# Second attention's score path: key and query operands packed into stacked partition halves, the row maximum folded into the second matmul, and the buffers around them resized

A Trainium2 kernel in raw Bass, reviewed for correctness before it was run.

## The reference

~~~python
import numpy as np
import jax
import jax.numpy as jnp
def _softmax(x, axis=-1):
    return jax.nn.softmax(x, axis=axis)
def _gelu(x):
    return jax.nn.gelu(x, approximate=True)
def _silu(x):
    return jax.nn.silu(x)
def _sigmoid(x):
    return jax.nn.sigmoid(x)
def _layernorm(x, axis=-1, eps=1e-05):
    m = jnp.mean(x, axis=axis, keepdims=True)
    v = jnp.var(x, axis=axis, keepdims=True)
    return (x - m) / jnp.sqrt(v + eps)
def _scatter_add(tgt, idx, src, axis=0):
    return tgt.at[idx].add(src)
def _segment_sum(src, seg, n):
    return jax.ops.segment_sum(src, seg, n)
kernel_name = 'mk_lm_tower_d1_tok_ids1024_r4_3caafe'
def setup_inputs(seed: int=0):
    np.random.seed(seed)
    _w = jnp.asarray
    def _rec_inputs():
        import jax
        import jax.numpy as jnp
        _rk = jax.random.key(seed)
        x = jax.random.randint(jax.random.fold_in(_rk, 1), (128, 128), 0, 12564, jnp.int32)
        return x
    x = _rec_inputs()
    def _L0_tok_setup():
        import jax, jax.numpy as jnp
        import numpy as np
        VOCAB = 50257
        D_MODEL = 256
        key = jax.random.key(seed)
        k_w, k_t = jax.random.split(key)
        weight = jax.random.truncated_normal(k_w, -3.0, 3.0, (VOCAB, D_MODEL), dtype=jnp.float32)
        token_ids = jax.random.randint(k_t, (8, 1024), 0, VOCAB)
        return {'token_ids': token_ids, 'weight': weight}
    _L0_tok_all = _L0_tok_setup()
    _L0_tok_in = {k: v for k, v in _L0_tok_all.items() if k in ('weight',)}
    del _L0_tok_all
    def _L0_attn_setup():
        import jax, jax.numpy as jnp
        import numpy as np
        B, S, D = (2, 512, 256)
        H, HD = (16, 64)
        WIN = 64
        def _band_mask(seq_len, window):
            i = jnp.arange(seq_len)[:, None]
            j = jnp.arange(seq_len)[None, :]
            return (j > i) | (j < i - window)
        key = jax.random.key(seed)
        ks = jax.random.split(key, 9)
        scale = 0.02
        x = jax.random.normal(ks[0], (B, S, D), dtype=jnp.float32)
        Wq = jax.random.normal(ks[1], (D, H * HD), dtype=jnp.float32) * scale
        Wk = jax.random.normal(ks[2], (D, H * HD), dtype=jnp.float32) * scale
        Wv = jax.random.normal(ks[3], (D, H * HD), dtype=jnp.float32) * scale
        Wo = jax.random.normal(ks[4], (H * HD, D), dtype=jnp.float32) * scale
        bq = jnp.zeros((H * HD,), jnp.float32)
        bk = jnp.zeros((H * HD,), jnp.float32)
        bv = jnp.zeros((H * HD,), jnp.float32)
        bo = jnp.zeros((D,), jnp.float32)
        return {'x': x, 'Wq': Wq, 'bq': bq, 'Wk': Wk, 'bk': bk, 'Wv': Wv, 'bv': bv, 'Wo': Wo, 'bo': bo}
    _L0_attn_all = _L0_attn_setup()
    _L0_attn_in = {k: v for k, v in _L0_attn_all.items() if k in ('Wq', 'bq', 'Wk', 'bk', 'Wv', 'bv', 'Wo', 'bo')}
    del _L0_attn_all
    def _L0_ffn_setup():
        import jax, jax.numpy as jnp
        import numpy as np
        from functools import partial
        HEADS = 16
        EPS = 1e-12
        def _l2_normalize(z):
            n = jnp.linalg.norm(z, axis=-1, keepdims=True)
            return z / jnp.maximum(n, EPS)
        key = jax.random.key(seed)
        kx, kq, kk, kv, ko, kf = jax.random.split(key, 6)
        B, S, D, L = (2, 512, 256, 256)
        scale = 0.02
        return {'x': jax.random.normal(kx, (B, S, D), dtype=jnp.float32), 'Wq': jax.random.normal(kq, (D, L), dtype=jnp.float32) * scale, 'Wk': jax.random.normal(kk, (D, L), dtype=jnp.float32) * scale, 'Wv': jax.random.normal(kv, (D, L), dtype=jnp.float32) * scale, 'Wo': jax.random.normal(ko, (L, D), dtype=jnp.float32) * scale, 'Wff': jax.random.normal(kf, (D, D), dtype=jnp.float32) * scale}
    _L0_ffn_all = _L0_ffn_setup()
    _L0_ffn_in = {k: v for k, v in _L0_ffn_all.items() if k in ('Wq', 'Wk', 'Wv', 'Wo', 'Wff')}
    del _L0_ffn_all
    return {'x': x, 'L0_tok_weight': _L0_tok_in['weight'], 'L0_attn_Wq': _L0_attn_in['Wq'], 'L0_attn_bq': _L0_attn_in['bq'], 'L0_attn_Wk': _L0_attn_in['Wk'], 'L0_attn_bk': _L0_attn_in['bk'], 'L0_attn_Wv': _L0_attn_in['Wv'], 'L0_attn_bv': _L0_attn_in['bv'], 'L0_attn_Wo': _L0_attn_in['Wo'], 'L0_attn_bo': _L0_attn_in['bo'], 'L0_ffn_Wq': _L0_ffn_in['Wq'], 'L0_ffn_Wk': _L0_ffn_in['Wk'], 'L0_ffn_Wv': _L0_ffn_in['Wv'], 'L0_ffn_Wo': _L0_ffn_in['Wo'], 'L0_ffn_Wff': _L0_ffn_in['Wff']}
def reference(x, L0_tok_weight, L0_attn_Wq, L0_attn_bq, L0_attn_Wk, L0_attn_bk, L0_attn_Wv, L0_attn_bv, L0_attn_Wo, L0_attn_bo, L0_ffn_Wq, L0_ffn_Wk, L0_ffn_Wv, L0_ffn_Wo, L0_ffn_Wff):
    import jax
    import jax.numpy as jnp
    def _L0_tok_ref(token_ids, weight):
        import jax, jax.numpy as jnp
        import numpy as np
        VOCAB = 50257
        D_MODEL = 256
        return weight[token_ids]
    def _L0_attn_ref(x, Wq, bq, Wk, bk, Wv, bv, Wo, bo):
        import jax, jax.numpy as jnp
        import numpy as np
        B, S, D = (2, 512, 256)
        H, HD = (16, 64)
        WIN = 64
        def _band_mask(seq_len, window):
            i = jnp.arange(seq_len)[:, None]
            j = jnp.arange(seq_len)[None, :]
            return (j > i) | (j < i - window)
        b, s, _ = x.shape
        q = (x @ Wq + bq).reshape(b, s, H, HD)
        k = (x @ Wk + bk).reshape(b, s, H, HD)
        v = (x @ Wv + bv).reshape(b, s, H, HD)
        scores = jnp.einsum('bihd,bjhd->bhij', q, k) / jnp.sqrt(jnp.float32(HD))
        mask = _band_mask(s, WIN)
        scores = jnp.where(mask[None, None, :, :], -jnp.inf, scores)
        attn = jax.nn.softmax(scores, axis=-1)
        out = jnp.einsum('bhij,bjhd->bihd', attn, v).reshape(b, s, H * HD)
        return out @ Wo + bo
    def _L0_ffn_ref(x, Wq, Wk, Wv, Wo, Wff):
        import jax, jax.numpy as jnp
        import numpy as np
        from functools import partial
        HEADS = 16
        EPS = 1e-12
        def _l2_normalize(z):
            n = jnp.linalg.norm(z, axis=-1, keepdims=True)
            return z / jnp.maximum(n, EPS)
        B, S, D = x.shape
        H = HEADS
        L = Wq.shape[1]
        dh = L // H
        def split_heads(t):
            return t.reshape(B, S, H, dh).transpose(0, 2, 1, 3).reshape(B * H, S, dh)
        q = split_heads(x @ Wq)
        k = split_heads(x @ Wk)
        v = split_heads(x @ Wv)
        scores = jnp.einsum('bqd,bkd->bkq', q, k) / jnp.sqrt(jnp.asarray(D, x.dtype))
        attn = jax.nn.softmax(scores, axis=-1)
        out = jnp.einsum('bkq,bkv->bqv', attn, v)
        z = out.reshape(B, H, S, dh).transpose(0, 2, 1, 3).reshape(B, S, L)
        z = z @ Wo
        z = _l2_normalize(z)
        z = z @ Wff
        z = _l2_normalize(z)
        z = jax.nn.gelu(z, approximate=False)
        return z
    h = _L0_tok_ref(x, L0_tok_weight)
    h = h + _L0_attn_ref(_layernorm(h, axis=-1), L0_attn_Wq, L0_attn_bq, L0_attn_Wk, L0_attn_bk, L0_attn_Wv, L0_attn_bv, L0_attn_Wo, L0_attn_bo)
    h = h + _L0_ffn_ref(_layernorm(h, axis=-1), L0_ffn_Wq, L0_ffn_Wk, L0_ffn_Wv, L0_ffn_Wo, L0_ffn_Wff)
    return h
_drawn_inputs = setup_inputs
def setup_inputs(seed=0):
    import zlib
    import numpy as np
    out = dict(_drawn_inputs(seed))
    spreads = {'L0_attn_bq': (0.0, 0.8),
     'L0_attn_bk': (0.0, 0.8),
     'L0_attn_bv': (0.0, 0.1),
     'L0_attn_bo': (0.0, 0.1)}
    factors = {'L0_attn_Wq': 8.0, 'L0_attn_Wk': 8.0, 'L0_ffn_Wq': 8.0, 'L0_ffn_Wk': 8.0}
    for name, (base, spread) in spreads.items():
        noise = np.random.default_rng([zlib.crc32(name.encode()), seed]).standard_normal(out[name].shape)
        drawn = base * np.exp(spread * noise) if base else spread * noise
        out[name] = jnp.asarray(drawn.astype(out[name].dtype))
    for name, factor in factors.items():
        out[name] = (out[name] * factor).astype(out[name].dtype)
    return out
~~~

## The kernel before

This version passed the check below.

Parts that the change does not touch are left out, as marked.

~~~python
import concourse.bass as bass
from concourse import mybir
from contextlib import ExitStack
F32 = mybir.dt.float32
F16 = mybir.dt.float16
BF16 = mybir.dt.bfloat16
I32 = mybir.dt.int32
ALU = mybir.AluOpType
ACT = mybir.ActivationFunctionType
AX = mybir.AxisListType
def tower_kernel(nc, tok, table, wq, bq, wk, bk, wv, bv, wo, bo, wq2, wk2, wv2, wo2, wff, out):
    P = 128
    NSEQ = out.shape[0]
    D = table.shape[1]
    DC = D // P
    H = 16
    HD = wq.shape[1] // H
    HC = wq.shape[1] // P
    G = 4
    NG = H // G
    T = 4
    U = T * NG
    NQUAD = NSEQ // T
    N = T * P
    VW = HD + 2
    DH2 = D // H
    H8 = P // DH2
    WIN = 64
    WS = 64.0
    SCALE1 = 1.0 / (HD ** 0.5) / (WS * WS)
    SCALE2 = 1.0 / (D ** 0.5) / (WS * WS)
    UNSCALE = 1.0 / (WS * WS)
    LN_EPS = 1e-5
    L2_EPS = 1e-12
    MASKED = -1e30
    V0 = U + 1
    LAST = V0 + U + 6
    PR = 2 * HC + 2 * T
    P3_JOBS = [(4 * t + 11 + e, w, t) for t in range(T) for e, w in enumerate(("x2", "qk2", "v2"))]
    XN_JOBS = [((8, 9, 10, 14)[t], "xn", t) for t in range(T)]
    LATE = 4
    P1_SLOTS = [V0 + x for x in (1, 1, 2, 4, 5, 5, 6, 8, 9, 10, 11, 12, 13, 14, 15, 16, 17, 18, 20, 21)]
    P1_JOBS = [(P1_SLOTS[j], "p1", j) for j in range(PR - LATE)]
    LATE_JOBS = [(j, "late", PR - LATE + j) for j in range(LATE)]
    T_JOBS = [(u + 5, "o", u) for u in range(U)] + [(V0 + 4 * t + 8, "z", t) for t in range(T)]
    P_JOBS = [sorted(x, key=lambda job: job[0]) for x in (LATE_JOBS + XN_JOBS + P3_JOBS + P1_JOBS, LATE_JOBS + P3_JOBS)]
    NPJ, NTJ = len(P_JOBS[False]), len(T_JOBS)
    PRO = T + PR - LATE
# ... lines 49 to 54 left out
    with ctx:
        def sb(name, shape, dt):
            return ctx.enter_context(nc.sbuf_tensor(name, shape, dt))
        def sem(name):
            return ctx.enter_context(nc.semaphore(name))
        w1_hi = sb("w1_hi", [P, 3, DC, H * HD], F16)
        w1_lo = sb("w1_lo", [P, 3, DC, H * HD], F16)
        wo_hi = sb("wo_hi", [P, HC, D], F16)
        wo_lo = sb("wo_lo", [P, HC, D], F16)
        w2_hi = sb("w2_hi", [P, 3, DC, D], F16)
        w2_lo = sb("w2_lo", [P, 3, DC, D], F16)
        wf_hi = sb("wf_hi", [P, DC, 2 * D], F16)
        wf_lo = sb("wf_lo", [P, DC, 2 * D], F16)
        bias_qk = sb("bias_qk", [P, 2, HC], F32)
        bv_col = sb("bv_col", [P, HC], F32)
        bo_row = sb("bo_row", [1, D], F32)
        c_row = sb("c_row", [1, D], F32)
        c_all = sb("c_all", [P, D], F32)
        ones_row = sb("ones_row", [1, P], F32)
        ident = sb("ident", [P, P], F32)
        ident_b = sb("ident_b", [P, P], BF16)
        band = sb("band", [P, G, P], BF16)
        pick = sb("pick", [P, G, P], BF16)
        pow_half = sb("pow_half", [P, T], F32)
        idx = sb("idx", [P, T], I32)
        rows = sb("rows", [P, T, D], F32)
        xn = sb("xn", [P, T, D], F32)
        res1 = sb("res1", [P, T, D], F32)
        h2 = sb("h2", [P, T, D], F32)
# ... lines 84 to 94 left out
        k_lo = sb("k_lo", [P, HC, N], F16)
        v_hi = sb("v_hi", [P, T, H, VW], F16)
        v_lo = sb("v_lo", [P, T, H, VW], F16)
        neg_max = sb("neg_max", [P, 2, G], BF16)
        maxT = sb("maxT", [P, 2, P], BF16)
        e_f = sb("e_f", [P, 2, G * P], F32)
        e_hi = sb("e_hi", [P, 3, G * P], F16)
        e_lo = sb("e_lo", [P, 3, G * P], F16)
        rsum = sb("rsum", [P, 2, G], F32)
        o_f = sb("o_f", [P, 2, G * HD], F32)
        oT_hi = sb("oT_hi", [P, 2, G * HD], F16)
        oT_lo = sb("oT_lo", [P, 2, G * HD], F16)
        q2_hilo = sb("q2_hilo", [P, T, 2, DC, P], F16)
        q2z = sb("q2z", [P, 2, 2, DC, H8, P], F16)
        k2_hi = sb("k2_hi", [P, T, DC, P], F16)
        k2_lo = sb("k2_lo", [P, T, DC, P], F16)
        v2 = sb("v2", [P, T, D], F32)
        f_hi = sb("f_hi", [P, 2, NG, G * P], F16)
        f_lo = sb("f_lo", [P, 2, NG, G * P], F16)
        sum2 = sb("sum2", [P, 2, H], F32)
        rsum2 = sb("rsum2", [P, 2, H], F32)
        v2n = sb("v2n", [P, D], F32)
        v2n_hi = sb("v2n_hi", [P, D], F16)
        v2n_lo = sb("v2n_lo", [P, D], F16)
        z_f = sb("z_f", [P, D], F32)
        zT_hi = sb("zT_hi", [P, D], F16)
        zT_lo = sb("zT_lo", [P, D], F16)
        z2 = x2
        square = sb("square", [P, 2, D], F32)
        ss = sb("ss", [P, 2, T], F32)
        inv = sb("inv", [P, 2, T], F32)
        y = sb("y", [P, T, D], F32)
        def flat32(x, pattern):
            return x.rearrange(pattern).bitcast(F32)
        in_q2z = flat32(q2z[:], "p b a c h n -> p (b a c h n)")
        in_qz_hi = flat32(qz_hi[:], "p c t h n -> p (c t h n)")
        in_qz_lo = flat32(qz_lo[:], "p c t h n -> p (c t h n)")
        st_w1 = [x.rearrange("p (c n) -> p c n", c=DC) for x in
                 (in_q2z[:, 0:2048], in_q2z[:, 2048:4096], flat32(k_hi[:], "p c n -> p (c n)"))]
        st_wo = flat32(k_lo[:], "p c n -> p (c n)").rearrange("p (c n) -> p c n", c=HC)
        st_w2 = [in_qz_hi[:, i * 512:(i + 1) * 512].rearrange("p (c n) -> p c n", c=DC) for i in range(3)]
        st_wo2 = in_qz_hi[:, 1536:2048].rearrange("p (c n) -> p c n", c=DC)
        st_wff, wo2T, st_wf = [in_qz_lo[:, i * 512:(i + 1) * 512].rearrange("p (c n) -> p c n", c=DC)
                               for i in range(3)]
        bank = [ctx.enter_context(nc.psum_tensor(f"bank{i}", [P, 512], F32)) for i in range(7)]
        SM, PB, ST, PV, TB, WO = bank[0], [bank[1], bank[0]], bank[2:4], bank[4], bank[5], bank[6]
        MT = ctx.enter_context(nc.psum_tensor("bank_mt", [P, 1024], BF16))
        w_in = sem("w_in")
        w_split = sem("w_split")
        w_tmp = sem("w_tmp")
        w_ps = sem("w_ps")
        w_bias = sem("w_bias")
        consts = sem("consts")
        cstep = sem("cstep")
        zeroed = sem("zeroed")
        pool_past = sem("pool_past")
        dve_past = sem("dve_past")
        sp_past = sem("sp_past")
        idx_in = sem("idx_in")
        gathered = sem("gathered")
        res1_ok = sem("res1_ok")
        ln1_st = sem("ln1_st")
        ln1_mv = sem("ln1_mv")
        ln1_eps = sem("ln1_eps")
        ln1_rs = sem("ln1_rs")
        xn_ok = sem("xn_ok")
        t_ps = sem("t_ps")
        t_hi = sem("t_hi")
# ... lines 163 to 206 left out
        out_q = out.rearrange("b s d -> s b d")
        def ge(eng, s, value):
            if not isinstance(value, int) or value > 0:
                eng.wait_ge(s, value)
# ... lines 211 to 229 left out
        NORMED_SLOT = 5
        Z_SLOT = {V0 + 4 * t + 7: t for t in range(T)}
        WF_SLOT = {V0 + 4 * t + 9: t for t in range(T)}
# ... lines 233 to 235 left out
        def _(sp):
            for i, w in enumerate((wq, wk, wv)):
                sp.dma_start(st_w1[i], w.rearrange("(c p) n -> p c n", p=P)).then_inc(w_in, 16)
            sp.dma_start(st_wo, wo.rearrange("(c p) n -> p c n", p=P)).then_inc(w_in, 16)
            for i, w in enumerate((wq2, wk2, wv2)):
                sp.dma_start(st_w2[i], w.rearrange("(c p) n -> p c n", p=P)).then_inc(w_in, 16)
            sp.dma_start(st_wo2, wo2.rearrange("(c p) n -> p c n", p=P)).then_inc(w_in, 16)
            sp.dma_start(st_wff, wff.rearrange("(c p) n -> p c n", p=P)).then_inc(w_in, 16)
            with nc.allow_non_contiguous_dma(reason="biases, once"):
                for i, b in enumerate((bq, bk)):
                    sp.dma_start(bias_qk[:, i, :], b.rearrange("(c p) -> p c", p=P)).then_inc(w_in, 16)
                sp.dma_start(bv_col[:], bv.rearrange("(c p) -> p c", p=P)).then_inc(w_in, 16)
            sp.dma_start(bo_row[:], bo.rearrange("(a n) -> a n", a=1)).then_inc(w_in, 16)
            sp.dma_start(idx[:], tok[:, 0:T]).then_inc(idx_in, 16)
            def store(n):
                sp.wait_ge(out_sum, n + 1)
                sp.sem_inc(sp_past, 1)
                sp.dma_start(out_q[:, bass.ds(n * T, T), :], y[:]).then_inc(stored, 16)
            def quad(it, first, last):
                if not last:
                    sp.wait_ge(gathered, it * (16 * T) + 16 * T)
                    sp.sem_inc(sp_past, 1)
                    sp.dma_start(idx[:], tok[:, bass.ds(it * T + T, T)]).then_inc(idx_in, 16)
                if not first:
                    store(it - 1)
                for n, (_, w, t) in enumerate(P_JOBS[last]):
                    if w == "qk2":
                        sp.wait_ge(p_lo, p_count(it, n))
                        sp.sem_inc(sp_past, 1)
                        ge(sp, s2_ps, it * U + (t - 1) * NG)
                        for h in range(H8):
                            r = slice(h * DH2, (h + 1) * DH2)
                            sp.dma_start(q2z[r, t % 2, :, :, h, :].rearrange("p a c n -> p (a c) n"),
                                         q2_hilo[r, t].rearrange("p a c n -> p (a c) n")).then_inc(q2z_in[t % 2], 16)
            quads(nc.sync, quad)
            store(NQUAD - 1)
            sp.wait_ge(stored, 16 * NQUAD)
        @block.gpsimd
        def _(pool):
            nc.gpsimd.memset(ident[:], 0.0).then_inc(cstep, 1)
            nc.gpsimd.memset(pick[:], 0.0).then_inc(cstep, 1)
            nc.gpsimd.memset(band[:], 0.0).then_inc(cstep, 1)
            pool.wait_ge(cstep, 3)
            nc.gpsimd.affine_select(out=ident[:], in_=ident[:], compare_op=ALU.not_equal, fill=1.0, base=0,
                                    pattern=[[-1, P]], channel_multiplier=1).then_inc(cstep, 1)
            nc.gpsimd.affine_select(out=pick[:], in_=pick[:], compare_op=ALU.not_equal, fill=1.0, base=0,
                                    pattern=[[-1, G], [0, P]], channel_multiplier=1).then_inc(consts, 1)
            nc.gpsimd.affine_select(out=band[:], in_=band[:], compare_op=ALU.is_ge, fill=MASKED, base=0,
                                    pattern=[[0, G], [-1, P]], channel_multiplier=1).then_inc(cstep, 1)
            pool.wait_ge(cstep, 5)
            nc.gpsimd.affine_select(out=band[:], in_=band[:], compare_op=ALU.is_ge, fill=MASKED, base=WIN,
                                    pattern=[[0, G], [1, P]], channel_multiplier=-1).then_inc(consts, 1)
            nc.gpsimd.tensor_copy(ident_b[:], ident[:]).then_inc(consts, 1)
            nc.gpsimd.memset(pow_half[:], -0.5).then_inc(consts, 1)
            nc.gpsimd.memset(maxT[:], 0.0).then_inc(consts, 1)
            nc.gpsimd.memset(ones_row[:], 1.0).then_inc(consts, 1)
            nc.gpsimd.memset(v_lo[:, :, :, HD:VW], 0.0).then_inc(consts, 1)
            nc.gpsimd.memset(v_hi[:, :, :, HD:HD + 1], 1.0).then_inc(consts, 1)
            nc.gpsimd.memset(v_hi[:, :, :, HD + 1:VW], 0.0).then_inc(consts, 1)
            def gather(n):
                pool.wait_ge(idx_in, n * 16 + 16)
# ... lines 297 to 336 left out
            def quad(it, first, last):
                for s in range(LAST):
# ... lines 339 to 372 left out
                    if 0 <= v < U:
                        t, g = v // NG, v % NG
                        pool.wait_ge(f_h, it * U + (v + 1))
                        nc.gpsimd.tensor_tensor(f_lo[:, t % 2, g], e_f[:, v % 2], f_hi[:, t % 2, g],
                                                ALU.subtract).then_inc(f_l, 1)
                    if s == V0 + 6 and not last:
                        residual(it + 1)
# ... lines 380 to 383 left out
        def _(act):
            act.wait_ge(w_in, 16 * 13)
            for i in range(3):
                nc.scalar.activation(w1_hi[:, i], st_w1[i], ACT.Copy, scale=WS).then_inc(w_tmp, 1)
            nc.scalar.activation(wo_hi[:], st_wo, ACT.Copy, scale=WS).then_inc(w_tmp, 1)
            for i in range(3):
                nc.scalar.activation(w2_hi[:, i], st_w2[i], ACT.Copy, scale=WS).then_inc(w_tmp, 1)
            nc.scalar.activation(wf_hi[:, :, 0:D], st_wo2, ACT.Copy, scale=WS).then_inc(w_tmp, 1)
            nc.scalar.activation(bias_qk[:], bias_qk[:], ACT.Copy, scale=WS).then_inc(w_bias, 1)
            act.wait_ge(w_ps, 3)
            for c in range(DC):
                nc.scalar.activation(st_wf[:, c], bank[2 + c][:, 0:D], ACT.Copy).then_inc(w_bias, 1)
            act.wait_ge(w_bias, 3)
            nc.scalar.activation(wf_hi[:, :, D:2 * D], st_wf, ACT.Copy, scale=WS).then_inc(w_tmp, 1)
            def transposed(b, w, i):
                if w in ("xn", "x2"):
                    dst = xT_hi[:, :, i * P:(i + 1) * P] if w == "xn" else x2T_hi[:]
                    nc.scalar.activation(dst, b[:, 0:D].rearrange("p (c n) -> p c n", c=DC),
                                         ACT.Copy).then_inc(p_hi, 1)
                else:
                    dst = oT_hi[:, i % 2] if w == "o" else zT_hi[:]
                    nc.scalar.activation(dst, b[:, 0:D], ACT.Copy).then_inc(t_hi, 1)
            def projected(b, j):
                if j < HC:
                    nc.scalar.activation(k_hi[:, j], b[:], ACT.Identity,
                                         bias=bias_qk[:, 1, j:j + 1]).then_inc(p_hi, 1)
                elif j < 2 * HC:
                    c = j - HC
                    for e in range(2):
                        r = slice(e * HD, (e + 1) * HD)
                        half = nc.scalar.activation(qz_hi[r, c, :, e, :], b[r, :].rearrange("p (t n) -> p t n", t=T),
                                                    ACT.Identity, bias=bias_qk[r, 0, c:c + 1])
                    half.then_inc(p_hi, 1)
                else:
                    t, e = (j - 2 * HC) // 2, j % 2
                    nc.scalar.activation(v_hi[:, t, e * 8:(e + 1) * 8, 0:HD],
                                         b[:].rearrange("p (h d) -> p h d", d=HD), ACT.Copy).then_inc(p_hi, 1)
            act.wait_ge(zeroed, 3)
            for t in range(T):
                act.wait_ge(p_ps, t + 1)
                transposed(PB[(t + 1) % 2], "xn", t)
            for j in range(PR - LATE):
                act.wait_ge(p_ps, T + j + 1)
                projected(PB[(j + 1) % 2], j)
            def gelu(n):
                act.wait_ge(y_ok, n * T + T)
                nc.scalar.activation(y[:], y[:], ACT.Gelu).then_inc(gelu_ok, 1)
            def quad(it, first, last):
                for s in range(LAST):
                    u = s - 1
                    if 0 <= u < U:
                        act.wait_ge(m_ps, it * (2 * U) + (u + 1))
                        nc.scalar.activation(maxT[0:G, u % 2], MT[0:G, 0:P], ACT.Copy).then_inc(m_sb, 1)
                    v = s - V0 - 1
                    if 0 <= v < U:
                        act.wait_ge(m_ps, it * (2 * U) + (U + v + 1))
                        nc.scalar.activation(maxT[0:G, v % 2], MT[0:G, 0:P], ACT.Copy).then_inc(m_sb, 1)
                    if s - 1 in V2N_SLOT:
                        t = V2N_SLOT[s - 1]
                        act.wait_ge(v2n_ok, it * T + (t + 1))
                        nc.scalar.activation(v2n_hi[:], v2n[:], ACT.Copy).then_inc(v2n_h, 1)
                    v = s - V0 - 2
                    if 0 <= v < U:
                        t, g = v // NG, v % NG
                        act.wait_ge(f_exp, it * U + (v + 1))
                        nc.scalar.activation(f_hi[:, t % 2, g], e_f[:, v % 2], ACT.Copy).then_inc(f_h, 1)
                    for n, w, i in t_jobs(s, "o"):
                        act.wait_ge(t_ps, t_count(it, n))
                        transposed(TB, w, i)
                    u = s - 1
                    if 0 <= u < U:
                        act.wait_ge(st_ps, it * U + (u + 1))
                        ge(act, e_l, it * U + (u - 1))
                        if u < 2:
                            ge(act, f_l, it * U)
                            ge(act, f_sum, it * U)
                        nc.scalar.activation(e_f[:, u % 2], ST[u % 2][:], ACT.Exp, scale=SCALE1).then_inc(e_exp, 1)
                    u = s - 2
                    if 0 <= u < U:
                        act.wait_ge(e_msk, it * U + (u + 1))
                        ge(act, pv_ps, it * U + (u - 2))
                        nc.scalar.activation(e_hi[:, u % 3], e_f[:, u % 2], ACT.Copy).then_inc(e_h, 1)
                    v = s - V0 - 1
                    if 0 <= v < U:
                        act.wait_ge(s2m_ps, it * U + (v + 1))
                        if v < 2:
                            act.wait_ge(e_l, it * U + U)
                        else:
                            act.wait_ge(f_l, it * U + (v - 1))
                            act.wait_ge(f_sum, it * U + (v - 1))
                        nc.scalar.activation(e_f[:, v % 2], ST[v % 2][:], ACT.Exp, scale=SCALE2).then_inc(f_exp, 1)
                    for n, w, i in t_jobs(s, "z"):
                        act.wait_ge(t_ps, t_count(it, n))
                        transposed(TB, w, i)
                    for n, w, i in p_jobs(s, last):
                        if w == "v2":
                            continue
                        act.wait_ge(p_ps, p_count(it, n))
                        b = PB[p_bank(last, n)]
                        if w in ("p1", "late"):
                            projected(b, i)
                        elif w != "qk2":
                            transposed(b, w, i)
                        else:
                            nc.scalar.activation(q2_hilo[:, i, 0].rearrange("p c n -> p (c n)"), b[:, 0:D], ACT.Copy)
                            nc.scalar.activation(k2_hi[:, i].rearrange("p c n -> p (c n)"), b[:, D:2 * D],
                                                 ACT.Copy).then_inc(p_hi, 1)
                    if s in Z_SLOT:
                        act.wait_ge(z_ps, it * T + (Z_SLOT[s] + 1))
                        nc.scalar.activation(z_f[:], PV[:, 0:D], ACT.Copy).then_inc(z_sb, 1)
                    if s in WF_SLOT:
                        t = WF_SLOT[s]
                        act.wait_ge(wf_ps, it * T + (t + 1))
                        for e in range(2):
                            nc.scalar.activation(square[:, e], WO[:, e * D:(e + 1) * D], ACT.Square,
                                                 accum_out=ss[:, e, t:t + 1]).then_inc(z2_ok, 1)
                        nc.scalar.activation(z2[:, t], WO[:, D:2 * D], ACT.Copy).then_inc(z2_ok, 1)
                    if s == NORMED_SLOT + 2 and not first:
                        gelu(it - 1)
# ... lines 503 to 505 left out
        def _(dve):
            for n, (lo, st, hi) in enumerate(
# ... lines 508 to 511 left out
                nc.vector.scalar_tensor_tensor(out=lo, in0=st, scalar=WS, in1=hi, op0=ALU.mult,
                                               op1=ALU.subtract).then_inc(w_split, 1)
            dve.wait_ge(w_ps, 1)
            for c in range(DC):
                nc.vector.tensor_copy(wo2T[:, c], bank[c][:, 0:D]).then_inc(w_split, 1)
            dve.wait_ge(w_tmp, 9)
            nc.vector.scalar_tensor_tensor(out=wf_lo[:, :, D:2 * D], in0=st_wf, scalar=WS, in1=wf_hi[:, :, D:2 * D],
                                           op0=ALU.mult, op1=ALU.subtract).then_inc(w_split, 7)
            dve.wait_ge(w_ps, 4)
            nc.vector.tensor_tensor(c_row[:], bank[4][0:1, 0:D], bo_row[:], ALU.add).then_inc(w_split, 1)
            dve.wait_ge(w_ps, 5)
            nc.vector.tensor_copy(c_all[:], bank[5][:, 0:D]).then_inc(w_bias, 2)
# ... lines 524 to 535 left out
            def ln1_apply(n, some):
                dve.wait_ge(ln1_rs, n + 1)
                for t in some:
                    nc.vector.tensor_scalar(xn[:, t], rows[:, t], mv[:, 0, t, 0:1], rstd[:, 0, t:t + 1],
                                            ALU.subtract, ALU.mult).then_inc(xn_ok, 1)
            def transposed(b, w, i):
                if w in ("xn", "x2"):
                    at = slice(i * P, (i + 1) * P)
                    lo, hi = (xT_lo[:, :, at], xT_hi[:, :, at]) if w == "xn" else (x2T_lo[:], x2T_hi[:])
                    nc.vector.tensor_tensor(lo, b[:, 0:D].rearrange("p (c n) -> p c n", c=DC), hi,
                                            ALU.subtract).then_inc(p_lo, 1)
                else:
                    lo, hi = (oT_lo[:, i % 2], oT_hi[:, i % 2]) if w == "o" else (zT_lo[:], zT_hi[:])
# ... lines 549 to 585 left out
            def quad(it, first, last):
                for s in range(LAST):
# ... lines 588 to 620 left out
                    if 0 <= u < U and u % NG == NG - 1:
                        t = u // NG
                        dve.wait_ge(ln2_rs, it * T + (t + 1))
                        nc.vector.tensor_scalar(x2[:, t], h2[:, t], mv[:, 1, t, 0:1], rstd[:, 1, t:t + 1],
                                                ALU.subtract, ALU.mult).then_inc(x2_ok, 1)
                    u = s - 6
                    if 0 <= u < U and u % NG == NG - 1:
# ... lines 628 to 642 left out
                    if s in V2N_SLOT:
                        t = V2N_SLOT[s]
                        dve.wait_ge(f_sum, it * U + (t + 1) * NG)
                        nc.vector.reciprocal(rsum2[:, t % 2], sum2[:, t % 2]).then_inc(r2_ok, 1)
                        dve.wait_ge(r2_ok, it * T + (t + 1))
# ... lines 648 to 652 left out
                    if s - 1 in V2N_SLOT:
                        t = V2N_SLOT[s - 1]
                        dve.wait_ge(v2n_h, it * T + (t + 1))
                        nc.vector.tensor_tensor(v2n_lo[:], v2n[:], v2n_hi[:], ALU.subtract).then_inc(v2n_l, 1)
                    for n, w, i in p_jobs(s, last):
                        b = PB[p_bank(last, n)]
                        if w == "v2":
                            dve.wait_ge(p_ps, p_count(it, n))
                            nc.vector.tensor_copy(v2[:, i], b[:, 0:D]).then_inc(p_lo, 1)
                            continue
                        dve.wait_ge(p_hi, p_hi_count(it, last, n))
                        if w in ("p1", "late"):
                            projected(b, i)
                        elif w != "qk2":
                            transposed(b, w, i)
                        else:
                            nc.vector.tensor_tensor(q2_hilo[:, i, 1].rearrange("p c n -> p (c n)"), b[:, 0:D],
                                                    q2_hilo[:, i, 0].rearrange("p c n -> p (c n)"), ALU.subtract)
                            nc.vector.tensor_tensor(k2_lo[:, i].rearrange("p c n -> p (c n)"), b[:, D:2 * D],
                                                    k2_hi[:, i].rearrange("p c n -> p (c n)"),
                                                    ALU.subtract).then_inc(p_lo, 1)
                    if s in (NORMED_SLOT, NORMED_SLOT + 1) and not first:
                        normed(it - 1, (0, 1) if s == NORMED_SLOT else (2, 3))
                    if s == NORMED_SLOT + 3 and not first:
                        finish(it - 1)
                    if s in (3, 4) and not last:
                        ln1(it + 1, (0, 1) if s == 3 else (2, 3))
                    if s in (6, 7) and not last:
                        ln1_apply(it + 1, (0, 1) if s == 6 else (2, 3))
            quads(nc.vector, quad)
            normed(NQUAD - 1, range(T))
            finish(NQUAD - 1)
        @block.tensor
        def _(pe):
            MM, TR = nc.tensor.matmul, nc.tensor.transpose
            def product(dst, a, b, first=True, last=True):
                n = 0
                for (ah, al), (bh, bl) in zip(a, b):
# ... lines 691 to 694 left out
                return ins
            pe.wait_ge(consts, 9)
            pe.wait_ge(cstep, 4)
            pe.wait_ge(w_in, 16 * 13)
# ... lines 699 to 703 left out
            for a in range(DC):
                for c in range(DC):
                    ins = MM(bank[2 + a][:, 0:D], wo2T[:, c, a * P:(a + 1) * P], st_wff[:, c], start=c == 0,
                             stop=c == DC - 1)
                ins.then_inc(w_ps, 1)
            for c in range(HC):
                ins = MM(bank[4][0:1, 0:D], bv_col[:, c:c + 1], st_wo[:, c], start=c == 0, stop=c == HC - 1)
            ins.then_inc(w_ps, 1)
            pe.wait_ge(w_split, 18)
            MM(bank[5][:, 0:D], ones_row[:], c_row[:], start=True, stop=True).then_inc(w_ps, 1)
            pe.wait_ge(w_bias, 5)
            pe.wait_ge(zeroed, 3)
            def cols(x, c, t):
                return x[:, c, t * P:(t + 1) * P]
            def transposed(b, src):
                for c in range(DC):
                    ins = TR(b[:, c * P:(c + 1) * P], src[:, c * P:(c + 1) * P], ident[:])
                return ins
            def projected(b, j):
                if j < 2 * HC:
                    w, c = (1, j) if j < HC else (0, j - HC)
                    m = [(w1_hi[:, w, i, c * P:(c + 1) * P], w1_lo[:, w, i, c * P:(c + 1) * P]) for i in range(DC)]
                    n = [(xT_hi[:, i], xT_lo[:, i]) for i in range(DC)]
                else:
                    t, e = (j - 2 * HC) // 2, j % 2
                    m = [(cols(xT_hi, i, t), cols(xT_lo, i, t)) for i in range(DC)]
                    n = [(w1_hi[:, 2, i, e * 512:(e + 1) * 512], w1_lo[:, 2, i, e * 512:(e + 1) * 512])
                         for i in range(DC)]
                product(b[:], m, n).then_inc(p_ps, 1)
            for t in range(T):
                pe.wait_ge(xn_ok, t + 1)
                ge(pe, p_lo, t - 1)
                transposed(PB[(t + 1) % 2], xn[:, t]).then_inc(p_ps, 1)
            pe.wait_ge(p_lo, T)
            for j in range(PR - LATE):
                ge(pe, p_lo, T + j - 1)
                projected(PB[(j + 1) % 2], j)
            def project(it, last, n, w, i):
                m = p_before(last, n)
                if m is not None:
                    pe.wait_ge(p_lo, p_count(it, m))
                elif p_bank(last, n) == 1:
                    pe.wait_ge(m_neg, it * (2 * U) + U)
                else:
                    pe.wait_ge(p_lo, it * NPJ + PRO)
                b = PB[p_bank(last, n)]
                if w in ("p1", "late"):
                    if w == "p1" and i == 0:
                        pe.wait_ge(p_lo, p_job_of(it, last, "xn", T - 1))
                    projected(b, i)
                    return
# ... lines 755 to 761 left out
                if w == "qk2":
                    pe.wait_ge(p_lo, p_job_of(it, last, "x2", i))
                    for e in range(2):
                        for c in range(DC):
# ... lines 766 to 774 left out
            def quad(it, first, last):
                for s in range(LAST):
                    u = s - 1
                    if 0 <= u < U:
                        pe.wait_ge(m_neg, it * (2 * U) + (u + 1))
                        ge(pe, m_sb, it * (2 * U) + u)
                        TR(MT[0:G, 0:P], neg_max[:, u % 2], ident_b[:]).then_inc(m_ps, 1)
                    v = s - V0 - 1
                    if 0 <= v < U:
                        pe.wait_ge(m_neg, it * (2 * U) + (U + v + 1))
                        pe.wait_ge(m_sb, it * (2 * U) + (U + v))
                        TR(MT[0:G, 0:P], neg_max[:, v % 2], ident_b[:]).then_inc(m_ps, 1)
                    if s < U:
                        t, g = s // NG, s % NG
                        if s >= 1:
                            pe.wait_ge(m_neg, it * (2 * U) + s)
                        else:
                            pe.wait_ge(p_lo, it * NPJ + PRO - 1)
                        MM(SM[:], ident_b[:], band[:].rearrange("p g n -> p (g n)"), start=True, stop=False,
                           skip_group_check=True)
                        for j in range(G):
                            c = g * 2 + j // 2
                            ins = MM(SM[:, j * P:(j + 1) * P], qz_hi[:, c, t, j % 2], cols(k_hi, c, t),
                                     start=False, stop=j == G - 1, skip_group_check=True)
                        ins.then_inc(sm_ps, 1)
                    v = s - V0
                    if 0 <= v < U:
                        t, g = v // NG, v % NG
                        c, h = g // 2, (g % 2) * G
                        if v < 2:
                            pe.wait_ge(e_exp, it * U + (U + v - 1))
                        else:
                            pe.wait_ge(f_exp, it * U + (v - 1))
                        if g == 0:
                            pe.wait_ge(q2z_in[t % 2], it * (8 * H8 * T) + 16 * H8 * (t // 2 + 1))
                        product(ST[v % 2][:], [(k2_hi[:, t, c], k2_lo[:, t, c])],
                                [(q2z[:, t % 2, 0, c, h:h + G].rearrange("p h n -> p (h n)"),
                                  q2z[:, t % 2, 1, c, h:h + G].rearrange("p h n -> p (h n)"))],
                                last=False).then_inc(s2_ps, 1)
                    for n, w, i in t_jobs(s, "o"):
                        pe.wait_ge(o_ok, it * U + (i + 1))
                        ge(pe, t_lo, t_count(it, n - 1))
                        transposed(TB, o_f[:, i % 2]).then_inc(t_ps, 1)
                    u = s - 1
                    if 0 <= u < U:
                        t, g = u // NG, u % NG
                        if u < 2:
                            ge(pe, f_exp, it * U)
                        else:
                            pe.wait_ge(e_exp, it * U + (u - 1))
                        for i in range(2):
                            c = g * 2 + i
                            product(ST[u % 2][:, i * 2 * P:(i + 1) * 2 * P],
                                    [(cols(k_hi, c, t), cols(k_lo, c, t))],
                                    [(qz_hi[:, c, t].rearrange("p h n -> p (h n)"),
                                      qz_lo[:, c, t].rearrange("p h n -> p (h n)"))], first=i == 0, last=False)
                        pe.wait_ge(m_sb, it * (2 * U) + (u + 1))
                        for j in range(G):
                            ins = MM(ST[u % 2][:, j * P:(j + 1) * P], pick[:, j], maxT[:, u % 2],
                                     start=False, stop=j == G - 1, skip_group_check=True)
                        ins.then_inc(st_ps, 1)
                    at_once = 1 if s >= V0 else 0
                    for n, w, i in p_jobs(s, last)[:at_once]:
                        project(it, last, n, w, i)
                    v = s - V0 - 1
                    if 0 <= v < U:
                        pe.wait_ge(m_sb, it * (2 * U) + (U + v + 1))
                        MM(ST[v % 2][:], maxT[:, v % 2], pick[:].rearrange("p g n -> p (g n)"), start=False,
                           stop=True, skip_group_check=True).then_inc(s2m_ps, 1)
                    for n, w, i in t_jobs(s, "z"):
                        pe.wait_ge(z_sb, it * T + (i + 1))
                        ge(pe, t_lo, t_count(it, n - 1))
                        transposed(TB, z_f[:]).then_inc(t_ps, 1)
                    u = s - 4
                    if 0 <= u < U:
                        t, g = u // NG, u % NG
                        pe.wait_ge(e_l, it * U + (u + 1))
                        if u >= 1:
                            pe.wait_ge(o_ok, it * U + u)
                        else:
# ... lines 855 to 876 left out
                    if s in Z_SLOT:
                        t = Z_SLOT[s]
                        pe.wait_ge(v2n_l, it * T + (t + 1))
                        pe.wait_ge(f_l, it * U + (t + 1) * NG)
                        if t >= 1:
                            pe.wait_ge(z_sb, it * T + t)
# ... lines 883 to 904 left out
_INS = ['L0_tok_weight', 'L0_attn_Wq', 'L0_attn_bq', 'L0_attn_Wk', 'L0_attn_bk', 'L0_attn_Wv', 'L0_attn_bv',
        'L0_attn_Wo', 'L0_attn_bo', 'L0_ffn_Wq', 'L0_ffn_Wk', 'L0_ffn_Wv', 'L0_ffn_Wo', 'L0_ffn_Wff']
def kernel(**inputs):
# ... lines 908 to 915 left out
    args = [nc.dram_tensor("in_x_dram", tok.shape, _mybir.dt.from_np(tok.dtype), kind="ExternalInput").ap()]
    for name in _INS:
        a = _np.ascontiguousarray(inputs[name])
        arrays[f"in_{name}_dram"] = a
        args.append(nc.dram_tensor(f"in_{name}_dram", a.shape, _mybir.dt.from_np(a.dtype), kind="ExternalInput").ap())
    shape = (x.shape[0], x.shape[1], inputs["L0_tok_weight"].shape[1])
    args.append(nc.dram_tensor("out_0_dram", shape, _mybir.dt.float32, kind="ExternalOutput").ap())
# ... lines 923 to 927 left out
~~~

## The change

Each head group of the second attention uses only 64 contraction rows, so the three hi/lo products plus the maximum matmul can be packed into two. The first matmul stacks the high and low halves of K (`k2_hl`) against the high half of Q placed in both partition halves. The second multiplies K-high by Q-low and adds the negated row maximum through four extra rows of `k2_hm` and constant pick rows in `q2z`. `q2_hilo` shrinks to two buffers, and `c_row` and `bo_row` move into scratch tiles, so SBUF use stays level.

~~~diff
--- before.py
+++ after.py
@@ -26,8 +26,10 @@
     DH2 = D // H
     H8 = P // DH2
     WIN = 64
     WS = 64.0
+    HALF = P // 2
+    PICK = 2.0 ** 15
     SCALE1 = 1.0 / (HD ** 0.5) / (WS * WS)
     SCALE2 = 1.0 / (D ** 0.5) / (WS * WS)
     UNSCALE = 1.0 / (WS * WS)
     LN_EPS = 1e-5
@@ -66,10 +68,8 @@
         wf_hi = sb("wf_hi", [P, DC, 2 * D], F16)
         wf_lo = sb("wf_lo", [P, DC, 2 * D], F16)
         bias_qk = sb("bias_qk", [P, 2, HC], F32)
         bv_col = sb("bv_col", [P, HC], F32)
-        bo_row = sb("bo_row", [1, D], F32)
-        c_row = sb("c_row", [1, D], F32)
         c_all = sb("c_all", [P, D], F32)
         ones_row = sb("ones_row", [1, P], F32)
         ident = sb("ident", [P, P], F32)
         ident_b = sb("ident_b", [P, P], BF16)
@@ -103,12 +103,12 @@
         rsum = sb("rsum", [P, 2, G], F32)
         o_f = sb("o_f", [P, 2, G * HD], F32)
         oT_hi = sb("oT_hi", [P, 2, G * HD], F16)
         oT_lo = sb("oT_lo", [P, 2, G * HD], F16)
-        q2_hilo = sb("q2_hilo", [P, T, 2, DC, P], F16)
+        q2_hilo = sb("q2_hilo", [P, 2, 2, DC, P], F16)
         q2z = sb("q2z", [P, 2, 2, DC, H8, P], F16)
-        k2_hi = sb("k2_hi", [P, T, DC, P], F16)
-        k2_lo = sb("k2_lo", [P, T, DC, P], F16)
+        k2_hl = sb("k2_hl", [P, T, DC, 2, P], F16)
+        k2_hm = sb("k2_hm", [HALF + G, T, DC, 2, P], F16)
         v2 = sb("v2", [P, T, D], F32)
         f_hi = sb("f_hi", [P, 2, NG, G * P], F16)
         f_lo = sb("f_lo", [P, 2, NG, G * P], F16)
         sum2 = sb("sum2", [P, 2, H], F32)
@@ -123,8 +123,9 @@
         square = sb("square", [P, 2, D], F32)
         ss = sb("ss", [P, 2, T], F32)
         inv = sb("inv", [P, 2, T], F32)
         y = sb("y", [P, T, D], F32)
+        c_row, bo_row = z_f[0:1, :], v2n[0:1, :]
         def flat32(x, pattern):
             return x.rearrange(pattern).bitcast(F32)
         in_q2z = flat32(q2z[:], "p b a c h n -> p (b a c h n)")
         in_qz_hi = flat32(qz_hi[:], "p c t h n -> p (c t h n)")
@@ -146,8 +147,9 @@
         w_bias = sem("w_bias")
         consts = sem("consts")
         cstep = sem("cstep")
         zeroed = sem("zeroed")
+        picked = sem("picked")
         pool_past = sem("pool_past")
         dve_past = sem("dve_past")
         sp_past = sem("sp_past")
         idx_in = sem("idx_in")
@@ -264,10 +266,13 @@
                         sp.sem_inc(sp_past, 1)
                         ge(sp, s2_ps, it * U + (t - 1) * NG)
                         for h in range(H8):
                             r = slice(h * DH2, (h + 1) * DH2)
-                            sp.dma_start(q2z[r, t % 2, :, :, h, :].rearrange("p a c n -> p (a c) n"),
-                                         q2_hilo[r, t].rearrange("p a c n -> p (a c) n")).then_inc(q2z_in[t % 2], 16)
+                            k = h % G * DH2
+                            sp.dma_start(q2z[k:k + DH2, t % 2, :, :, h, :].rearrange("p a c n -> p (a c) n"),
+                                         q2_hilo[r, t % 2].rearrange("p a c n -> p (a c) n")).then_inc(q2z_in[t % 2], 16)
+                            sp.dma_start(q2z[HALF + k:HALF + k + DH2, t % 2, 0, :, h, :],
+                                         q2_hilo[r, t % 2, 0]).then_inc(q2z_in[t % 2], 16)
             quads(nc.sync, quad)
             store(NQUAD - 1)
             sp.wait_ge(stored, 16 * NQUAD)
         @block.gpsimd
@@ -417,9 +422,15 @@
                 else:
                     t, e = (j - 2 * HC) // 2, j % 2
                     nc.scalar.activation(v_hi[:, t, e * 8:(e + 1) * 8, 0:HD],
                                          b[:].rearrange("p (h d) -> p h d", d=HD), ACT.Copy).then_inc(p_hi, 1)
+            act.wait_ge(consts, 9)
             act.wait_ge(zeroed, 3)
+            for b in range(2):
+                for c in range(DC):
+                    for e in range(2):
+                        nc.scalar.activation(q2z[HALF:HALF + G, b, 1, c, e * G:(e + 1) * G], pick[0:G], ACT.Copy,
+                                             scale=PICK).then_inc(picked, 1)
             for t in range(T):
                 act.wait_ge(p_ps, t + 1)
                 transposed(PB[(t + 1) % 2], "xn", t)
             for j in range(PR - LATE):
@@ -436,9 +447,10 @@
                         nc.scalar.activation(maxT[0:G, u % 2], MT[0:G, 0:P], ACT.Copy).then_inc(m_sb, 1)
                     v = s - V0 - 1
                     if 0 <= v < U:
                         act.wait_ge(m_ps, it * (2 * U) + (U + v + 1))
-                        nc.scalar.activation(maxT[0:G, v % 2], MT[0:G, 0:P], ACT.Copy).then_inc(m_sb, 1)
+                        nc.scalar.activation(k2_hm[HALF:HALF + G, v // NG, (v % NG) // 2, v % 2], MT[0:G, 0:P],
+                                             ACT.Copy, scale=1.0 / PICK).then_inc(m_sb, 1)
                     if s - 1 in V2N_SLOT:
                         t = V2N_SLOT[s - 1]
                         act.wait_ge(v2n_ok, it * T + (t + 1))
                         nc.scalar.activation(v2n_hi[:], v2n[:], ACT.Copy).then_inc(v2n_h, 1)
@@ -484,11 +496,15 @@
                             projected(b, i)
                         elif w != "qk2":
                             transposed(b, w, i)
                         else:
-                            nc.scalar.activation(q2_hilo[:, i, 0].rearrange("p c n -> p (c n)"), b[:, 0:D], ACT.Copy)
-                            nc.scalar.activation(k2_hi[:, i].rearrange("p c n -> p (c n)"), b[:, D:2 * D],
-                                                 ACT.Copy).then_inc(p_hi, 1)
+                            ge(act, q2z_in[i % 2], it * (16 * H8 * T) + 32 * H8 * (i // 2))
+                            nc.scalar.activation(q2_hilo[:, i % 2, 0].rearrange("p c n -> p (c n)"), b[:, 0:D], ACT.Copy)
+                            for e in range(2):
+                                half = nc.scalar.activation(
+                                    k2_hl[0:HALF, i, :, e], b[e * HALF:(e + 1) * HALF, D:2 * D].rearrange(
+                                        "p (c n) -> p c n", c=DC), ACT.Copy)
+                            half.then_inc(p_hi, 1)
                     if s in Z_SLOT:
                         act.wait_ge(z_ps, it * T + (Z_SLOT[s] + 1))
                         nc.scalar.activation(z_f[:], PV[:, 0:D], ACT.Copy).then_inc(z_sb, 1)
                     if s in WF_SLOT:
@@ -665,13 +681,15 @@
                             projected(b, i)
                         elif w != "qk2":
                             transposed(b, w, i)
                         else:
-                            nc.vector.tensor_tensor(q2_hilo[:, i, 1].rearrange("p c n -> p (c n)"), b[:, 0:D],
-                                                    q2_hilo[:, i, 0].rearrange("p c n -> p (c n)"), ALU.subtract)
-                            nc.vector.tensor_tensor(k2_lo[:, i].rearrange("p c n -> p (c n)"), b[:, D:2 * D],
-                                                    k2_hi[:, i].rearrange("p c n -> p (c n)"),
-                                                    ALU.subtract).then_inc(p_lo, 1)
+                            nc.vector.tensor_tensor(q2_hilo[:, i % 2, 1].rearrange("p c n -> p (c n)"), b[:, 0:D],
+                                                    q2_hilo[:, i % 2, 0].rearrange("p c n -> p (c n)"), ALU.subtract)
+                            for e in range(2):
+                                nc.vector.tensor_tensor(
+                                    k2_hl[HALF:P, i, :, e], b[e * HALF:(e + 1) * HALF, D:2 * D].rearrange(
+                                        "p (c n) -> p c n", c=DC), k2_hl[0:HALF, i, :, e], ALU.subtract)
+                            nc.vector.tensor_copy(k2_hm[0:HALF, i], k2_hl[0:HALF, i]).then_inc(p_lo, 1)
                     if s in (NORMED_SLOT, NORMED_SLOT + 1) and not first:
                         normed(it - 1, (0, 1) if s == NORMED_SLOT else (2, 3))
                     if s == NORMED_SLOT + 3 and not first:
                         finish(it - 1)
@@ -712,8 +730,9 @@
             pe.wait_ge(w_split, 18)
             MM(bank[5][:, 0:D], ones_row[:], c_row[:], start=True, stop=True).then_inc(w_ps, 1)
             pe.wait_ge(w_bias, 5)
             pe.wait_ge(zeroed, 3)
+            pe.wait_ge(picked, 4 * DC)
             def cols(x, c, t):
                 return x[:, c, t * P:(t + 1) * P]
             def transposed(b, src):
                 for c in range(DC):
@@ -805,13 +824,12 @@
                             pe.wait_ge(e_exp, it * U + (U + v - 1))
                         else:
                             pe.wait_ge(f_exp, it * U + (v - 1))
                         if g == 0:
-                            pe.wait_ge(q2z_in[t % 2], it * (8 * H8 * T) + 16 * H8 * (t // 2 + 1))
-                        product(ST[v % 2][:], [(k2_hi[:, t, c], k2_lo[:, t, c])],
-                                [(q2z[:, t % 2, 0, c, h:h + G].rearrange("p h n -> p (h n)"),
-                                  q2z[:, t % 2, 1, c, h:h + G].rearrange("p h n -> p (h n)"))],
-                                last=False).then_inc(s2_ps, 1)
+                            pe.wait_ge(q2z_in[t % 2], it * (16 * H8 * T) + 32 * H8 * (t // 2 + 1))
+                        MM(ST[v % 2][:], k2_hl[:, t, c, g % 2],
+                           q2z[:, t % 2, 0, c, h:h + G].rearrange("p h n -> p (h n)"), start=True, stop=False,
+                           skip_group_check=True).then_inc(s2_ps, 1)
                     for n, w, i in t_jobs(s, "o"):
                         pe.wait_ge(o_ok, it * U + (i + 1))
                         ge(pe, t_lo, t_count(it, n - 1))
                         transposed(TB, o_f[:, i % 2]).then_inc(t_ps, 1)
@@ -837,10 +855,13 @@
                     for n, w, i in p_jobs(s, last)[:at_once]:
                         project(it, last, n, w, i)
                     v = s - V0 - 1
                     if 0 <= v < U:
+                        t, g = v // NG, v % NG
+                        c, h = g // 2, (g % 2) * G
                         pe.wait_ge(m_sb, it * (2 * U) + (U + v + 1))
-                        MM(ST[v % 2][:], maxT[:, v % 2], pick[:].rearrange("p g n -> p (g n)"), start=False,
+                        MM(ST[v % 2][:], k2_hm[:, t, c, g % 2],
+                           q2z[0:HALF + G, t % 2, 1, c, h:h + G].rearrange("p h n -> p (h n)"), start=False,
                            stop=True, skip_group_check=True).then_inc(s2m_ps, 1)
                     for n, w, i in t_jobs(s, "z"):
                         pe.wait_ge(z_sb, it * T + (i + 1))
                         ge(pe, t_lo, t_count(it, n - 1))
~~~

## The check

The check is the build for the chip, then a run in the instruction-level simulator with its race detector on. The run must end, and the outputs must be finite and agree with the reference within bounds. The ways it can end:

A. it passes
B. a data race: two accesses to the same memory (SBUF, PSUM or DRAM) that nothing orders, a PSUM bank conflict among them
C. a semaphore race: a wait that different increments can meet, or an increment or clear that is not ordered with a wait and can change what the wait sees
D. deadlock or hang: instructions wait on each other for ever, whether the build finds the cycle, the simulator stops, or the run times out
E. NaN or inf turns up in an output or on the way
F. wrong values: finite, but they differ from the reference by more than the check allows
G. a read of memory that was never written or still holds another tile's data, or an access out of bounds
H. the build refuses the kernel: no space, an operand or instruction that the hardware rules do not allow, or a check of the builder such as low-precision accumulation
I. the chip stops the program with an error

## The review, before the run

**Layout.** Head `h` of a chunk lands at rows `k = h % G * DH2`, once for hi and lo together and once at `HALF + k` for hi only. `k2_hl[..., e]` takes rows `e*64..e*64+63` of the projection, which are heads `4e..4e+3`. The matmul uses `g % 2` and `h = (g % 2) * G`, so the two agree. Rows 64..67 of the lo plane hold the pick constants, and no head's DMA writes that plane above row 63. `(v % NG) // 2, v % 2` on ACT matches `c, g % 2` on PE. Every byte the two matmuls read has been written.

**Numerics.** `PICK` = 32768 fits fp16. Scaled scores are a few 1e5, so the stored maximum is about 10, and its bf16 bits survive in fp16. The maximum now omits the K·Q-low term. That shifts the exponent by roughly 0.002, and softmax cancels the shift.

**Space and legality.** `k2_hl` plus `k2_hm` add 4096 bytes per partition. `q2_hilo` gives back 2048 and the two rows give back 2048. The DVE subtraction for `e = 1` pairs PSUM rows from 64 with SBUF rows from 0. By the Trainium skill's VectorE page, the start-partition check compares SBUF inputs only. K = 68 is a plain partial contraction.

**Counts.** One `t` issues 8 × 2 DMAs of 16, which is 256 = `32 * H8`. Two `t` per buffer per quad give 512 = `16 * H8 * T`. The PE wait matches. `picked` gets 2·2·2 = 8 = `4 * DC`.

**`q2_hilo` with two buffers.** ACT waits `ge(act, q2z_in[i % 2], ...)` for the DMAs of `i - 2` before overwriting. DVE follows through `p_hi`. Safe, and no cycle: those DMAs depend only on earlier slots.

**`k2_hl` and `k2_hm`.** They are indexed by all four `t`, so reuse comes one quad later. It is ordered by PE program order through `p_ps`, `p_hi` and `m_ps`. The DVE increment sits on the last op, the copy into `k2_hm`.

**`c_row` and `bo_row` aliases.** Both are finished in the prologue, before `z_f` and `v2n` are first written behind later PE and DVE events.

**`q2z` reuse.** This is the least trustworthy place. Before the change, every read of `q2z` finished when `s2_ps` incremented. Now the lo plane is read by the second matmul, `q2z[0:HALF + G, t % 2, 1, c, h:h + G]`, which signals `s2m_ps`. The SP guard before refilling the buffer is still `ge(sp, s2_ps, it * U + (t - 1) * NG)`.

Take t = 2, which reuses buffer 0 from t = 0, with V0 = 17:
- The `qk2` job for t = 2 is in slot 4·2+12 = 20.
- The first matmul of v = 3, the last group of t = 0, is in slot 20, and there `s2_ps` reaches `it*U + 4`.
- The second matmul of v = 3 is in slot V0+1+3 = 21.

SP's other wait is `p_lo` of that `qk2` job. ACT's part of the job follows its slot-20 Exp, which covers `s2m_ps` only through v = 2. The slot-21 matmul needs `m_sb` for v = 3, and ACT produces that after the slot-20 `qk2` work. So neither SP wait can imply that the matmul has finished.

SP may therefore DMA t = 2's lo values for heads 4..7, chunk 1, into `q2z[..., 0, 1, 1, 4:8, :]` while PE still has to read t = 0's values there. t = 3 repeats this on buffer 1: `qk2` in slot 24, second matmul of v = 7 in slot 25. For t = 0 and t = 1 the last readers are in the previous quad, and PE program order covers them.

DMA latency may often let the matmul read first, but no semaphore enforces that. A wait on `s2m_ps` with the same value would be needed.

Chances: A 6%, B 84%, C 2%, D 2%, E 1%, F 2%, G 1%, H 2%, I 0%.

Forecast: B

## The result

The version failed with a data race.

~~~text
RaceCondition: Single-core race (core 0)
WRITE(q2z) without proper synchronization with prior op READ(q2z) which is PE instruction #874, but this WRITE is only synchronized with PE instructions through #859. The current op is SDMA packets on HWDGE queue of SP (qSPDynamicHW) engines 0,1,2,3,4,5,6,7,8,9,10,11,12,13,14,15 (#55 on engine 0).
Prior Instruction I-5362 :  PE Matmult wait:S[m_sb]>=20 out=[dt.float32@bank3_set:[[512, 128], [1, 512]]] in=[dt.float16@q2z_set+3584:[[8192, 68], [1, 512]], dt.float16@k2_hm_set+384:[[2048, 68], [1, 128]]] start_tensor_calc=False stop_tensor_calc=True tile_size=(128, 128) tile_position=(0, 0)  update:S[s2m_ps]++1
Current Instruction I-116 :  SP DMACopy out=[dt.float16@q2z_set+512:[[8192, 16], [1024, 4], [1, 128]]] in=[dt.float16@q2_hilo_set+65536:[[1024, 16], [128, 4], [1, 128]]] queue=qSPDynamicHW mode=Copy oob_is_err=True cce_op=AluOpType.bypass single_packet=False ant_dge_precooked=False  update:S[q2z_in0]+=16
~~~

## The repair

A later version passed the same check. Against the failing version:

~~~diff
--- before.py
+++ after.py
@@ -258,19 +258,19 @@
                     sp.wait_ge(gathered, it * (16 * T) + 16 * T)
                     sp.sem_inc(sp_past, 1)
                     sp.dma_start(idx[:], tok[:, bass.ds(it * T + T, T)]).then_inc(idx_in, 16)
                 if not first:
                     store(it - 1)
                 for n, (_, w, t) in enumerate(P_JOBS[last]):
                     if w == "qk2":
                         sp.wait_ge(p_lo, p_count(it, n))
                         sp.sem_inc(sp_past, 1)
-                        ge(sp, s2_ps, it * U + (t - 1) * NG)
+                        ge(sp, s2m_ps, it * U + (t - 1) * NG)
                         for h in range(H8):
                             r = slice(h * DH2, (h + 1) * DH2)
                             k = h % G * DH2
                             sp.dma_start(q2z[k:k + DH2, t % 2, :, :, h, :].rearrange("p a c n -> p (a c) n"),
                                          q2_hilo[r, t % 2].rearrange("p a c n -> p (a c) n")).then_inc(q2z_in[t % 2], 16)
                             sp.dma_start(q2z[HALF + k:HALF + k + DH2, t % 2, 0, :, h, :],
                                          q2_hilo[r, t % 2, 0]).then_inc(q2z_in[t % 2], 16)
             quads(nc.sync, quad)
             store(NQUAD - 1)
~~~

## Why

**The fault.** The change moved the last read of `q2z` from a head group's opening `product` call to the later matmul that adds the maximum, and left SP's refill guard on the opening matmul.

Before, `product(ST[v % 2][:], ...)` read both planes of `q2z` and incremented `s2_ps`. The maximum matmul read only `maxT` and `pick`. So `ge(sp, s2_ps, it * U + (t - 1) * NG)` covered every read of the buffer.

Now the low plane is read by `q2z[0:HALF + G, t % 2, 1, c, h:h + G]`. That matmul runs one slot later and increments `s2m_ps`. SP still waits on `s2_ps`.

**The read in the message.** It waits for `m_sb` >= 20. With `it` = 0 and U = 16, U + v + 1 = 20 gives v = 3, so t = 0 and g = 3. The operand offsets agree:
- `q2z_set+3584` is 2048 (low plane) + 1024 (c = 1) + 512 (h = 4), in buffer 0.
- `k2_hm_set+384` is c = 1 (256) + e = 1 (128), at t = 0.
- `bank3` is `ST[1]`.

**The write.** `q2z_set+512` is h = 4 in buffer 0. Its source offset 65536 is row 64 at 1024 elements per row, and row 64 is `h * DH2` for h = 4. The four blocks it writes, one per plane and chunk, start at 512, 1536, 2560 and 3584, and the last is where the matmul reads. The semaphore is `q2z_in0`, so t is even.

It is t = 2 of the same quad. The DMAs for t = 0 come before the first matmul of v = 0, which waits for them. In the next quad, the guard for t = 0 asks for `s2_ps` >= 12, which lies past this read in PE order.

**Order of events.** V0 = 17.
- The first matmul of v = 3 is in slot 20 and brings `s2_ps` to 4. That satisfies the guard for t = 2.
- The `qk2` job for t = 2 is also in slot 20. On ACT it follows the Exp that waits for `s2m_ps` >= 3, that is, through v = 2.
- SP's `p_lo` wait therefore reaches the second matmul of v = 2, but not that of v = 3 in slot 21.

This also explains why h = 4 is the first reported. The DMAs for h = 0..3 overlap the reads of v = 0 and v = 2, which are ordered. The extra DMAs into the upper half write only the high plane, whose reads `s2_ps` still covers.

**The repair.** It changes one line: `ge(sp, s2m_ps, it * U + (t - 1) * NG)`. The threshold stays, because `s2m_ps` also rises once per v, U per quad. At t = 2 it needs 4, the second matmul of v = 3. At t = 3 it needs 8. At t = 0 and t = 1 of a later quad it needs the last group of t = 2 and of t = 3 in the previous quad.

The high-plane reads stay covered, since the first matmul of each v precedes its second in PE order.

The later wait closes no cycle. The second matmul of v = 3 takes its `q2z` operand from the t = 0 load, and the refilled buffer is first needed by v = 8 in slot 25.

This cures the fault: the write is now ordered after its last reader. The other lines printed with it are unchanged context.

**Not settled.** The evidence does not show whether the outputs would have been wrong, since the run stopped at the race. The report names only t = 2; the same gap at t = 3 (`qk2` in slot 24, last read in slot 25) follows from the code.

## On a chip

Yes, it could do harm on a chip: no semaphore keeps the DMA from landing before the matmul reads, and then the last group of t = 0 would use low parts of Q from t = 2, giving finite but wrong scores. The Trainium skill's architecture overview calls unsynchronised access to the same memory a real hazard. Whether DMA latency would hide it in practice, and how large the error would be, is not shown.

## The review in hindsight

The review was right in both cause and letter. The deciding step was asking which semaphore the last reader of `q2z` now signals, and comparing it with the guard: "Now the lo plane is read by the second matmul ... which signals `s2m_ps`."

It did not stop at the mismatch. It counted slots 20 and 21 and checked that SP's other wait, on `p_lo`, reached only v = 2 through ACT's Exp. That closed the indirect path that could have made the stale guard harmless. It also named heads 4..7 of chunk 1 in the low plane of buffer 0, which is what the reported matmul reads; the reported write is the DMA for h = 4.

Its numerical estimates, such as the shift of 0.002, were not tested by the run, which stopped at the race.

## What to carry to other kernels

When a buffer gains a new, later reader, find every guard that lets the buffer be refilled and check that its waits cover every reader, the new last one included. A wait on the last reader covers the earlier ones only where something orders them before it, as PE order does here. A count that was right for the earlier reader can keep its value and still be on the wrong semaphore. Then check whether any other wait of the writer reaches the new reader indirectly, following the waits at every reuse and the tightest first, because the stale guard is a race wherever nothing orders the write after that read.
